# A change to a kernel

A Trainium2 kernel in raw Bass. Each change is traced through the code before it is run; then its result is given, and at the end why.

## The inputs

From the reference program:

~~~python
kernel_name = 'mk_perceiver_d1_seqx_r8_b6b185'
~~~

The reference program's inputs, by name, type and shape:

~~~text
x: float32 [16, 32, 512]
ctx_4096: float32 [16, 512, 512]
L0_xattn_W_lin1: float32 [64, 256]
L0_xattn_b_lin1: float32 [64]
L0_xattn_W_lin2: float32 [64, 256]
L0_xattn_b_lin2: float32 [64]
L0_xattn_W_conv1: float32 [32, 64]
L0_xattn_W_conv2: float32 [64, 64]
L0_xattn_W_conv3: float32 [32, 128]
L0_attn_norm_w: float32 [512]
L0_attn_in_proj_w: float32 [18560, 512]
L0_attn_conv_w: float32 [10240, 4]
L0_attn_conv_b: float32 [10240]
L0_attn_dt_bias: float32 [128]
L0_attn_A_log: float32 [128]
L0_attn_Dp: float32 [128]
L0_attn_gnorm_w: float32 [8192]
L0_attn_out_proj_w: float32 [512, 8192]
L0_ffn_w1q: float32 [1376, 128]
L0_ffn_a1: float32 [2, 512]
L0_ffn_b1: float32 [1376, 2]
L0_ffn_w3q: float32 [1376, 128]
L0_ffn_a3: float32 [2, 512]
L0_ffn_b3: float32 [1376, 2]
L0_ffn_w2q: float32 [512, 344]
L0_ffn_a2: float32 [2, 1376]
L0_ffn_b2: float32 [512, 2]
~~~

## The kernel

This version passes the check below. Parts that the changes do not touch are left out, as marked.

~~~python
from contextlib import ExitStack
import concourse.bass as bass
from concourse import mybir
F32 = mybir.dt.float32
F16 = mybir.dt.float16
BF16 = mybir.dt.bfloat16
I32 = mybir.dt.int32
ALU = mybir.AluOpType
ACT = mybir.ActivationFunctionType
X = mybir.AxisListType.X
B, S, D = 16, 32, 512
N = D
C = S
NT = N // 128
M = 4
K = 10
# ... lines 17 to 19 left out
PTS = 3
# ... lines 21 to 25 left out
GC = 32 * SUBS
# ... lines 27 to 29 left out
EPS = 1e-5
SLOPE = 0.2
HEADS, HD, GR, NST, TAPS = 128, 64, 8, 128, 4
INNER = HEADS * HD
TOK = B * S
TT = TOK // 128
DT = D // 128
CT_ = INNER // 128
TPG = CT_ // GR
FQ = 344
FR = 3
FP = -(-FQ // FR)
FQP = FR * FP
FFH = 4 * FQP + 128 - FP
# ... lines 44 to 67 left out
    def link(ins, wait=True):
        count[0] += 1
        ins.then_inc(sem, 1)
        if wait:
            eng.wait_ge(sem, count[0])
        return ins
    link.count = count
    return link
def keys_and_ranks(nc, io, scratch, rank, weights, latn, fixed):
    with ExitStack() as ctx:
        def sb(name, shape, dt=F32):
            return ctx.enter_context(nc.sbuf_tensor(name, shape, dt))
        used = []
        def sem(name):
            used.append(ctx.enter_context(nc.semaphore(name)))
            return used[-1]
# ... lines 84 to 92 left out
        mv = sb("mv", [128, 4, 2])
# ... lines 94 to 108 left out
        turn = sb("turn", [128, 2, 2, P64], I32)
# ... lines 110 to 114 left out
        ident = sb("ident_w", [128, 128])
# ... lines 116 to 119 left out
        both = sb("both", [128, 2, C])
# ... lines 121 to 139 left out
        var_ready = sem("var_ready")
# ... lines 141 to 149 left out
        turned = sem("w_turned")
# ... lines 151 to 160 left out
        rstd_ready = sem("rstd_ready")
# ... lines 162 to 210 left out
        def _(pe):
# ... lines 212 to 243 left out
            def column_sums(s):
                g = s // NS
                (curve, b), t = divmod(g, B), s % NS
                for e in range(2):
                    rows = less[:, t, :] if shared(g) and e else sign[:, t, e, :]
# ... lines 249 to 322 left out
        def _(dve):
# ... lines 324 to 399 left out
            v.tensor_scalar(mv[:, :, 1], mv[:, :, 1], EPS, None, ALU.add).then_inc(var_ready, 1)
# ... lines 401 to 406 left out
            for bit in range(BITS - 1, 0, -1):
                low = 2 ** bit - 1
# ... lines 409 to 438 left out
            dve.sem_inc(rstd_ready, 1)
# ... lines 440 to 474 left out
        def _(pool):
# ... lines 476 to 482 left out
                link(g.tensor_copy(W["bias"][:, :], raw[:, C + 128:C + 129]))
# ... lines 484 to 495 left out
            pool.wait_ge(rstd_ready, 1)
# ... lines 497 to 515 left out
def inverse_root(v, link, out, var, root, tmp):
    link(v.reciprocal(out, root))
    link(v.tensor_tensor(tmp, out, out, ALU.mult))
    link(v.tensor_tensor(tmp, tmp, var, ALU.mult))
    link(v.tensor_scalar(tmp, tmp, -0.5, 1.5, ALU.mult, ALU.add))
    return link(v.tensor_tensor(out, out, tmp, ALU.mult))
# ... lines 522 to 534 left out
def gather_windows(nc, io, scratch, layer, O, feats, runs, perm, rank, fixed):
    with ExitStack() as ctx:
        def sb(name, shape, dt=F32):
            return ctx.enter_context(nc.sbuf_tensor(name + layer, shape, dt))
        used = []
        def sem(name):
            used.append(ctx.enter_context(nc.semaphore(name + "_gw" + layer)))
            return used[-1]
        H2 = EXT // 2
        ident, rep, place = (fixed[name] for name in ("ident", "rep", "place"))
# ... lines 545 to 575 left out
        LATE = M * NT - HOT
# ... lines 577 to 582 left out
        def rows(tile, k, at, *dims):
# ... lines 584 to 638 left out
        def _(dve):
# ... lines 640 to 644 left out
            def step(k, at):
# ... lines 646 to 660 left out
                if at(1):
# ... lines 662 to 674 left out
                    v.tensor_tensor(flat[:, 0, 0:PTS * K, 0:2].rearrange("p (n j) r -> p n j r", n=PTS),
                                    rows(pext, k % 2, 0, (K, PTS), (1, K), (K * PTS, 2)),
                                    rows(cen, k, 0, (1, PTS), (0, K), (PTS, 2)), ALU.subtract).then_inc(q_v, 1)
# ... lines 678 to 713 left out
        def _(act):
            act.sem_inc(cen_ready, 2)
            act.wait_ge(rank_turned, 2)
            def distance(b, j):
                mt = HOT + j
                nc.scalar.activation(apart[:, j % 3, :], place[:, :], ACT.Abs,
                                     bias=minus_rank[:, bass.ds(b + perm[mt // NT] * B, 1), mt % NT])\
                    .then_inc(apart_ready, 1)
            def hots(b, h, j0, j1):
                if j0 == 0:
                    distance(b, 0)
                for j in range(j0, j1):
# ... lines 726 to 729 left out
                    nc.scalar.activation(onehot[:, h, HOT + j, :], apart[:, j % 3, :], ACT.Relu, scale=-1.0,
                                         bias=unit[:, :]).then_inc(late_hot, 1)
            def step(k, at):
                if at(0):
# ... lines 734 to 742 left out
                    nc.scalar.activation(t16[:, h, :], ptok[:, h, 0:NT * C], ACT.Copy).then_inc(t16_ready, 1)
# ... lines 744 to 770 left out
def window_attention(nc, io, scratch, layer, O, W, hmax, stat):
    T = B * GROUPS
# ... lines 773 to 781 left out
    with ExitStack() as ctx:
        def sb(name, shape, dt=F32):
            return ctx.enter_context(nc.sbuf_tensor(name + layer, shape, dt))
        def ps(name, shape):
            return ctx.enter_context(nc.psum_tensor(name + layer, shape, F32))
        used = []
        def sem(name):
            used.append(ctx.enter_context(nc.semaphore(name + "_wa" + layer)))
            return used[-1]
# ... lines 791 to 801 left out
        A = sb("Ap", [128, ND, GC])
# ... lines 803 to 824 left out
        turned = sem("turned_p")
# ... lines 826 to 875 left out
        def _(pe):
# ... lines 877 to 903 left out
            def mix(k, at):
                if at(5) and (k - 5) % SL == SL - 1:
# ... lines 906 to 920 left out
                    pe.wait_ge(turned, t + 1 + NA)
# ... lines 922 to 934 left out
        def _(dve):
# ... lines 936 to 943 left out
            dve.sem_inc(turned, NA)
            dve.sem_inc(hmax_done, 2)
            def step(k, at):
# ... lines 947 to 955 left out
                if at(4):
# ... lines 957 to 959 left out
                    v.transpose(AT[:, k5 % NA, :], A[:, k5 % ND, :]).then_inc(turned, 1)
# ... lines 961 to 973 left out
        def _(pool):
# ... lines 975 to 982 left out
            def step(k, at):
# ... lines 984 to 990 left out
                if at(3):
                    (t, _), p = at(3), (k - 3) % ND
                    pool.wait_ge(r_ready, t + 1)
                    pool.wait_ge(turned, t + 1 + NA - ND)
# ... lines 995 to 999 left out
        def _(act):
            act.dma_start(maskL[:, :], io["maskL"]).then_inc(const_in, 16)
            act.dma_start(maskR[:, :], io["maskR"]).then_inc(const_in, 16)
            for k in range(NQ // 2, NQ):
                for c in range(1, SEG):
                    nc.scalar.activation(wide(k, c), column(c), ACT.Copy).then_inc(wide_late, 1)
# ... lines 1006 to 1010 left out
            def step(k, at):
# ... lines 1012 to 1017 left out
                if at(1):
# ... lines 1019 to 1021 left out
                    nc.scalar.activation(like(Vs[:, kv % RV, :], O, O), blocks(p, 32, O), ACT.Copy).then_inc(vs_ready, 1)
                if at(6) and (k - 6) % SL == SL - 1:
                    (t, r), k6 = at(6), (k - 6) % U
                    q, p = pack(r, k6), k6 // SL % 2
                    rows = pH[:, p, 0:GC].rearrange("p (s x) -> p s x", x=32)[:, :, 0:PTS * K]
# ... lines 1027 to 1030 left out
                if at(2):
# ... lines 1032 to 1034 left out
                    nc.scalar.activation(valid(E[:, p, :]), valid(Dm[:, p, :]), ACT.Exp, scale=32.0 ** -0.5).then_inc(exped, 1)
# ... lines 1036 to 1043 left out
def windows_and_attention(nc, io, scratch, layer, O, feats, runs, perm, rank, fixed, W, hmax, stat, field):
    T = B * GROUPS
# ... lines 1046 to 1055 left out
    with ExitStack() as ctx:
        def sb(name, shape, dt=F32):
            return ctx.enter_context(nc.sbuf_tensor(name + layer, shape, dt))
        used = []
        def sem(name):
            used.append(ctx.enter_context(nc.semaphore(name + "_wa" + layer)))
            return used[-1]
        ident, rep, place = (fixed[name] for name in ("ident", "rep", "place"))
# ... lines 1064 to 1097 left out
        pH = ctx.enter_context(nc.psum_tensor("pH" + layer, [128, 2, 512], F32))
# ... lines 1099 to 1116 left out
        LATE = M * NT - HOT
# ... lines 1118 to 1135 left out
        turned = sem("turned_p")
# ... lines 1137 to 1143 left out
        def rows(tile, k, at, *dims):
# ... lines 1145 to 1235 left out
        def _(pool):
# ... lines 1237 to 1262 left out
            def step(k, at):
# ... lines 1264 to 1270 left out
                if at(3):
                    (t, _), p = at(3), (k - 3) % ND
                    pool.wait_ge(r_ready, t + 1)
                    pool.wait_ge(turned, t + 1 + NA - ND)
# ... lines 1275 to 1279 left out
        def _(dve):
# ... lines 1281 to 1285 left out
            dve.sem_inc(turned, NA)
            dve.sem_inc(hmax_done, 2)
            def gather_step(k, at):
# ... lines 1289 to 1303 left out
                if at(1):
# ... lines 1305 to 1317 left out
                    v.tensor_tensor(flat[:, 0, 0:PTS * K, 0:2].rearrange("p (n j) r -> p n j r", n=PTS),
                                    rows(pext, k % 2, 0, (K, PTS), (1, K), (K * PTS, 2)),
                                    rows(cen, k, 0, (1, PTS), (0, K), (PTS, 2)), ALU.subtract).then_inc(q_v, 1)
# ... lines 1321 to 1336 left out
            def turn(k, at):
                if at(4):
                    (t, r), k5 = at(4), (k - 4) % U
                    dve.wait_ge(probs, t + 1 + ND)
                    dve.wait_ge(mixed, pack(r, k5) + (RV - NA) // SL + 1)
                    v.transpose(AT[:, k5 % NA, :], A[:, k5 % ND, :]).then_inc(turned, 1)
# ... lines 1343 to 1362 left out
        def _(pe):
# ... lines 1364 to 1418 left out
            def mix(k, at):
                if at(5) and (k - 5) % SL == SL - 1:
# ... lines 1421 to 1433 left out
                    pe.wait_ge(turned, t + 1 + NA)
# ... lines 1435 to 1452 left out
        def _(act):
# ... lines 1454 to 1462 left out
            def distance(b, j):
                mt = HOT + j
                nc.scalar.activation(apart[:, j % 3, :], place[:, :], ACT.Abs,
                                     bias=minus_rank[:, bass.ds(b + perm[mt // NT] * B, 1), mt % NT])\
                    .then_inc(apart_ready, 1)
            def hots(b, h, j0, j1):
                if j0 == 0:
                    distance(b, 0)
                for j in range(j0, j1):
# ... lines 1472 to 1475 left out
                    nc.scalar.activation(onehot[:, h, HOT + j, :], apart[:, j % 3, :], ACT.Relu, scale=-1.0,
                                         bias=unit[:, :]).then_inc(late_hot, 1)
            def gather_step(k, at):
                if at(0):
# ... lines 1480 to 1488 left out
                    nc.scalar.activation(t16[:, h, :], ptok[:, h, 0:NT * C], ACT.Copy).then_inc(t16_ready, 1)
# ... lines 1490 to 1510 left out
            def step(k, at):
# ... lines 1512 to 1517 left out
                if at(1):
# ... lines 1519 to 1521 left out
                    nc.scalar.activation(like(Vs[:, kv % RV, :], O, O), blocks(p, 32, O), ACT.Copy).then_inc(vs_ready, 1)
                if at(6) and (k - 6) % SL == SL - 1:
                    (t, r), k6 = at(6), (k - 6) % U
                    q, p = pack(r, k6), k6 // SL % 2
                    rows = pH[:, p, 0:GC].rearrange("p (s x) -> p s x", x=32)[:, :, 0:PTS * K]
# ... lines 1527 to 1530 left out
                if at(2):
# ... lines 1532 to 1534 left out
                    nc.scalar.activation(valid(E[:, p, :]), valid(Dm[:, p, :]), ACT.Exp, scale=32.0 ** -0.5).then_inc(exped, 1)
# ... lines 1536 to 1544 left out
def instance_scales(v, link, dve, A, W, stat, part, mean, var, root, scale, shift, tmp, var_ready, root_ready):
    amax, bias = W["amax"][:, :], W["bias"][:, :]
# ... lines 1547 to 1551 left out
    v.tensor_scalar(var[:, :], var[:, :], amax, EPS, ALU.mult, ALU.add).then_inc(var_ready, 1)
    link(v.tensor_scalar(mean[:, :], part[:, 0, :], amax, bias, ALU.mult, ALU.add))
    link(v.tensor_scalar(mean[:, :], mean[:, :], -1.0, bias, ALU.mult, ALU.add))
    dve.wait_ge(root_ready, 1)
# ... lines 1556 to 1558 left out
def instance_norm(nc, io, scratch, layer, O, W, hmax, stat, w, latn):
    A = B * O // 128
    with ExitStack() as ctx:
        def sb(name, shape, dt=F32):
            return ctx.enter_context(nc.sbuf_tensor(name + layer, shape, dt))
        used = []
        def sem(name):
            used.append(ctx.enter_context(nc.semaphore(name + "_in" + layer)))
            return used[-1]
# ... lines 1568 to 1571 left out
        scale = sb("scale_i", [128, A])
        shift = sb("shift_i", [128, A])
        tmp = sb("tmp_i", [128, A])
        ph = ctx.enter_context(nc.psum_tensor("ph_i", [128, TT, 512], F32))
        var_ready = sem("var_ready_i")
        root_ready = sem("root_ready_i")
# ... lines 1578 to 1600 left out
        def _(act):
            act.wait_ge(var_ready, 1)
            nc.scalar.activation(root[:, :], var[:, :], ACT.Sqrt).then_inc(root_ready, 1)
# ... lines 1604 to 1608 left out
            for q in range(TT):
                act.wait_ge(joined, q + 1)
                nc.scalar.activation(latn[:, q, :], ph[:, q, :], ACT.Copy).then_inc(kept, 1)
# ... lines 1612 to 1628 left out
def join_features(nc, io, w, kept, f2, W, stat, x1, row):
    A = B * 2 * C // 128
    HQ = TT // 2
    with ExitStack() as ctx:
        def sb(name, shape, dt=F32):
            return ctx.enter_context(nc.sbuf_tensor(name, shape, dt))
        used = []
        def sem(name):
            used.append(ctx.enter_context(nc.semaphore(name)))
            return used[-1]
# ... lines 1639 to 1643 left out
        scale = sb("scale_j", [128, A])
        shift = sb("shift_j", [128, A])
        tmp_i = sb("tmp_i", [128, A])
        st = sb("st_j", [128, TT, 6])
        mv = sb("mv_j", [128, TT, 2])
# ... lines 1649 to 1654 left out
        tmp = sb("tmp_j", [128, TT])
# ... lines 1656 to 1666 left out
        var_ready = sem("var_ready_j")
        root_ready = sem("root_ready_j")
        rstd_ready = sem("rstd_ready_j")
# ... lines 1670 to 1691 left out
        def _(act):
# ... lines 1693 to 1699 left out
            for half in range(2):
                act.wait_ge(var_ready, half + 1)
                nc.scalar.activation(root[:, half * HQ:half * HQ + HQ], var[:, half * HQ:half * HQ + HQ], ACT.Sqrt)\
                    .then_inc(root_ready, 1)
                act.wait_ge(rstd_ready, half + 1)
                for q in range(half * HQ, half * HQ + HQ):
                    nc.scalar.activation(x1[:, q, :], ph[:, q, :], ACT.Identity, scale=rstd[:, q:q + 1],
                                         bias=back[:, q:q + 1]).then_inc(normed, 1)
# ... lines 1708 to 1710 left out
        def _(dve):
            v = nc.vector
            link = chain(dve, v_chain)
            def scales(half):
# ... lines 1715 to 1719 left out
                v.tensor_scalar(var[:, at], mv[:, at, 1], EPS, None, ALU.add).then_inc(var_ready, 1)
                dve.wait_ge(root_ready, half + 1)
                inverse_root(v, link, rstd[:, at], var[:, at], root[:, at], tmp[:, at])
                v.scalar_tensor_tensor(back[:, at], mv[:, at, 0], -1.0, rstd[:, at], ALU.mult, ALU.mult)\
                    .then_inc(rstd_ready, 1)
# ... lines 1725 to 1750 left out
            v.tensor_scalar(var1[:, 1, :], mv1[:, :, 1], 1.0 + EPS, EPS * EPS, ALU.mult, ALU.add).then_inc(var1_ready, 1)
            dve.wait_ge(root1_ready, 1)
            inverse_root(v, link, row[:, 1:3, :], var1[:, :, :], root1[:, :, :], tmp1[:, :, :])
def cross_attention(nc, io, scratch, x1, row):
    with ExitStack() as ctx:
        def sb(name, shape, dt=F32):
            return ctx.enter_context(nc.sbuf_tensor(name, shape, dt))
        rank = sb("rank", [128, M * B, NT])
        fixed = {"ident": sb("ident_g", [32, 32]), "rep": sb("rep", [32, 128]), "place": sb("place", [128, EXT], F16)}
# ... lines 1760 to 1764 left out
        for layer, O in (("1", C), ("2", 2 * C)):
            W = {n: sb(n + layer, [128, O], F16) for n in ("neigh_hi", "neigh_lo", "center")}
# ... lines 1767 to 1782 left out
def row_norm(nc, v, link, act_sqrt, src, dst, st, mv, tmp):
    for t in range(TT):
        link(v.bn_stats(st[:, t, :], src[:, t, :]))
        link(v.bn_aggr(mv[:, t, :], st[:, t, :]))
    root, rstd, rtmp = (tmp[:, i, :] for i in range(3))
    act_sqrt(v.tensor_scalar(mv[:, :, 1], mv[:, :, 1], EPS, None, ALU.add))
    inverse_root(v, link, rstd, mv[:, :, 1], root, rtmp)
    for t in range(TT):
        link(v.tensor_scalar(dst[:, t, :], src[:, t, :], mv[:, t, 0:1], rstd[:, t:t + 1],
                             ALU.subtract, ALU.mult))
def mamba_prepare(nc, io, scratch, P):
    NB = 2 * GR
    LATE = TAPS - 1
    with ExitStack() as ctx:
        def sb(name, shape, dt=F32):
            return ctx.enter_context(nc.sbuf_tensor(name, shape, dt))
        used = []
        def sem(name):
            used.append(ctx.enter_context(nc.semaphore(name)))
            return used[-1]
        ident = sb("ident_p", [128, 128])
# ... lines 1804 to 1813 left out
        sp_ = sb("sp", [128, 6, TOK])
# ... lines 1815 to 1817 left out
        W = sb("W_s", [128, 4, DT, 128])
# ... lines 1819 to 1822 left out
        pt = ctx.enter_context(nc.psum_tensor("pt_p", [128, 4, 512], F32))
        pr = ctx.enter_context(nc.psum_tensor("pr_p", [128, 4, 512], F32))
# ... lines 1825 to 1831 left out
        turned = sem("turned_h")
# ... lines 1833 to 1861 left out
        def _(sp):
            def weights(t):
                sp.dma_start(W[:, t % 4, :, :], io["in_proj"][2 * CT_ + channel(t)]).then_inc(t_in[t % 4], 16)
            sp.dma_start(ident[:, :], io["ident"]).then_inc(i_in, 16)
# ... lines 1866 to 1877 left out
        def _(act):
# ... lines 1879 to 1886 left out
            def tap(t):
# ... lines 1888 to 1891 left out
                nc.scalar.activation(cv[:, t % 2, :, :].rearrange("p b s -> p (b s)"), pr[:, t % 4, :], ACT.Identity,
                                     scale=taps[:, c + LATE:c + TAPS],
                                     bias=P["conv"][:, CT_ * 5 + c + TAPS:CT_ * 5 + c + TAPS + 1]).then_inc(tapped, 1)
# ... lines 1895 to 1905 left out
            for d in range(DT):
                act.wait_ge(hT_ready, d + 1)
                nc.scalar.activation(P["h16"][:, 0, d, :], P["hT"][:, d, :], ACT.Copy).then_inc(h_high, 1)
# ... lines 1909 to 1911 left out
            nc.scalar.activation(sp_[:, 2, :], sp_[:, 1, :], ACT.Exp, scale=-1.0).then_inc(exp_ready, 1)
# ... lines 1913 to 1923 left out
            for i in range(0, S, 2):
                act.wait_ge(seg_ready, i + 2)
                nc.scalar.activation(P["decay"][:, :, :, i:i + 2].rearrange("p q h i -> p i (q h)"),
                                     pr[:, i % 4:i % 4 + 2, :], ACT.Exp).then_inc(decay_ready, 2)
# ... lines 1928 to 1934 left out
        def _(dve):
# ... lines 1936 to 1958 left out
            for d in range(DT):
                dve.wait_ge(turned, d + 1)
                v.tensor_scalar(P["hT"][:, d, :], pt[:, d, :], nw[:, d:d + 1], None, ALU.mult).then_inc(hT_ready, 1)
# ... lines 1962 to 2016 left out
        def _(pe):
# ... lines 2018 to 2028 left out
            for d in range(DT):
# ... lines 2030 to 2032 left out
                last.then_inc(turned, 1)
# ... lines 2034 to 2038 left out
            for t in range(NB):
                if t == 0:
                    pe.wait_ge(h_split, DT)
# ... lines 2042 to 2072 left out
def mamba_mix(nc, io, scratch, P):
    T, U = CT_, TPG
    LATE = TAPS - 1
    with ExitStack() as ctx:
        def sb(name, shape, dt=F32):
            return ctx.enter_context(nc.sbuf_tensor(name, shape, dt))
        def ps(name, shape):
            return ctx.enter_context(nc.psum_tensor(name, shape, F32))
        used = []
        def sem(name):
            used.append(ctx.enter_context(nc.semaphore(name)))
            return used[-1]
        ident = sb("ident_m", [128, 128])
# ... lines 2086 to 2152 left out
        def _(sp):
# ... lines 2154 to 2170 left out
            sp.dma_start(ident[:, :], io["ident"]).then_inc(const_in, 16)
# ... lines 2172 to 2240 left out
        def _(act):
# ... lines 2242 to 2247 left out
            def step(k, at):
                if at(0):
# ... lines 2250 to 2254 left out
                    nc.scalar.activation(sg[:, k % 4, :], pG[:, :], ACT.Silu, scale=2.0 ** -10).then_inc(gate_silu, 1)
                if at(3):
# ... lines 2257 to 2259 left out
                    nc.scalar.activation(Wo16[:, k3 % 2, 0, :], Wo[:, k3 % 2, :], ACT.Copy,
                                         scale=2.0 ** 10).then_inc(wo_high, 1)
                    act.wait_ge(yg_ready, t + 5)
                    nc.scalar.activation(yw[:, k3 % 2, 0, :], yg[:, k3 % 2, :], ACT.Copy,
                                         scale=chan[:, 1, bass.ds(t, 1)]).then_inc(yw_high, 1)
                    act.wait_ge(sq_summed, t + 1)
                    nc.scalar.activation(sq[:, k3 % 2, :], yg[:, k3 % 2, :], ACT.Square).then_inc(sq_ready, 1)
                if at(4) and (k - 4) % U == U - 1:
# ... lines 2268 to 2270 left out
                    for q in range(TT):
                        nc.scalar.activation(raw_o[:, q, :], pO[:, q, :], ACT.Copy).then_inc(drained, 1)
                if at(0):
# ... lines 2274 to 2276 left out
                    nc.scalar.activation(cv[:, k % 2, :, :].rearrange("p b s -> p (b s)"), pX[:, :], ACT.Identity,
                                         scale=taps[:, bass.ds(t * 5 + TAPS - 1, 1)],
                                         bias=P["conv"][:, bass.ds(t * 5 + TAPS, 1)]).then_inc(tapped, 1)
# ... lines 2280 to 2283 left out
            def split_step(k, at):
                if at(0) and not (isinstance(at(0)[0], int) and at(0)[0] < 2):
                    t, r = at(0)
                    for i, raw, raw_in, used_mm in ((0, Wg, g_in, gate_mm), (1, Wh, h_in, hid_mm)):
                        act.wait_ge(raw_in[k % 2], loads(k, r))
                        act.wait_ge(used_mm, t + 1)
                        nc.scalar.activation(W16[:, i, k % 4, 0, :, :], raw[:, k % 2, :, :], ACT.Copy,
                                             scale=2.0 ** 10).then_inc(w_high, 1)
# ... lines 2292 to 2380 left out
        def _(pool):
# ... lines 2382 to 2384 left out
            def step(k, at):
# ... lines 2386 to 2394 left out
                if at(3):
                    (t, r), k3 = at(3), (k - 3) % U
                    pool.wait_ge(sq_ready, t + 3)
                    if k3 == 0:
                        if not (isinstance(r, int) and r == 0):
                            pool.wait_ge(ssq_mm, r)
                        nc.gpsimd.tensor_tensor(sqsum[:, 0, :], sq[:, 0, :], zero[:, :].to_broadcast([128, TOK]),
# ... lines 2402 to 2424 left out
def feed_forward(nc, io, scratch, P, out):
    with ExitStack() as ctx:
        def sb(name, shape, dt=F32):
            return ctx.enter_context(nc.sbuf_tensor(name, shape, dt))
        used = []
        def sem(name):
            used.append(ctx.enter_context(nc.semaphore(name)))
            return used[-1]
        HT = 4 * FR
        LR = 38
        EARLY = {7: (0, 0), 8: (1, 0), 9: (2, 0), 10: (0, 1), 11: (1, 1)}
        UP = 2.0 ** 10
        ident = sb("ident_f", [128, 128])
        w13 = sb("w13_f", [128, 2, FFH])
        W16 = sb("W16_f", [128, 2, 2, FFH], F16)
        w2 = sb("w2_f", [FP, FR, D])
        W2 = sb("W2_f", [FP, 2, FR, D], F16)
# ... lines 2442 to 2447 stand in the diff
        A2 = sb("A2_f", [FP, HT, 4], F16)
        b2 = sb("b2_f", [4, D])
        x2 = P["acc"]
# ... lines 2451 to 2461 stand in the diff
        u = sb("u_f", [FP, 2, TOK])
        u16 = sb("u16_f", [FP, 2, 2, TOK], F16)
        uf = sb("uf_f", [FP, FR, TOK])
        uf16 = sb("uf16_f", [FP, 2, FR, TOK], F16)
        res = sb("res_f", [128, TT, D])
        pt = ctx.enter_context(nc.psum_tensor("pt_f", [128, 2, 512], F32))
        pl = ctx.enter_context(nc.psum_tensor("pl_f", [128, 512], F32))
        pg = ctx.enter_context(nc.psum_tensor("pg_f", [128, 2, 512], F32))
        pu = ctx.enter_context(nc.psum_tensor("pu_f", [128, 2, 512], F32))
        pr = ctx.enter_context(nc.psum_tensor("pr_f", [128, 512], F32))
        i_in = sem("i_in_f")
        w_in = sem("w_in_f")
        a_in = sem("a_in_f")
        b_in = sem("b_in_f")
# ... lines 2476 to 2485 stand in the diff
        w_split = sem("w_split_f")
        b_high = sem("b_high_f")
        b_split = sem("b_split_f")
        w2_high = sem("w2_high_f")
# ... lines 2490 to 2495 stand in the diff
        u_ready = sem("u_ready_f")
        u_high = sem("u_high_f")
        u_split = sem("u_split_f")
        uf_ready = sem("uf_ready_f")
        uf_high = sem("uf_high_f")
        uf_split = sem("uf_split_f")
        la2_mm = sem("la2_mm")
        la2_ready = sem("la2_ready")
        out_mm = sem("out_mm_f")
        res_ready = sem("res_ready_f")
        stored = sem("stored_f")
# ... lines 2507 to 2514 stand in the diff
            return uf[:, n // 4, :] if n % 4 == 0 else u[:, n % 2, :]
        @block.sync
        def _(sp):
# ... lines 2518 to 2526 stand in the diff
            for q in range(TT):
                sp.wait_ge(res_ready, q + 1)
                sp.dma_start(out.rearrange("b s d -> (b s) d")[q * 128:(q + 1) * 128, :], res[:, q, :])\
                    .then_inc(stored, 16)
# ... lines 2531 to 2548 stand in the diff
                    act.wait_ge(u_ready, n - 1)
                nc.scalar.activation(sg[:, n % 2, :], pg[0:FP, n % 2, :], ACT.Silu, scale=1.0 / UP).then_inc(silued, 1)
                act.wait_ge(u_ready, n + 1)
# ... lines 2552 to 2557 stand in the diff
            act.wait_ge(uf_ready, 3 * FR)
            nc.scalar.activation(uf16[:, 0, FR - 1, :], uf[:, FR - 1, :], ACT.Copy).then_inc(uf_high, 1)
        @block.vector
# ... lines 2561 to 2598 stand in the diff
                dve.wait_ge(silued, n + 1)
                if n >= 2:
                    dve.wait_ge(u_split, n - 1)
                    dve.wait_ge(u_high, n - 1)
                    dve.wait_ge(uf_ready, 3 * ((n - 2) // 4) + (n - 2) % 4)
                v.scalar_tensor_tensor(u_of(n), sg[:, n % 2, :], 1.0 / UP, pu[0:FP, n % 2, :], ALU.mult, ALU.mult)\
                    .then_inc(u_ready, 1)
                dve.wait_ge(u_high, n + 1)
                if n >= 2:
# ... lines 2608 to 2613 stand in the diff
                    r = n // 4 - 1
                    dve.wait_ge(uf_high, r + 1)
                    v.tensor_tensor(uf16[:, 1, r, :], uf[:, r, :], uf16[:, 0, r, :], ALU.subtract).then_inc(uf_split, 1)
            dve.wait_ge(uf_high, FR)
            v.tensor_tensor(uf16[:, 1, FR - 1, :], uf[:, FR - 1, :], uf16[:, 0, FR - 1, :], ALU.subtract)\
                .then_inc(uf_split, 1)
            dve.wait_ge(la2_mm, HT)
            v.tensor_scalar(la2[:, :], pl[0:4, :], 0.5, None, ALU.mult).then_inc(la2_ready, 1)
            for q in range(TT):
                dve.wait_ge(out_mm, q + 1)
                v.scalar_tensor_tensor(res[:, q, :], out_of(q), 1.0 / UP, x2[:, q, :],
# ... lines 2625 to 2631 left out
                        pool.wait_ge(u_high, n)
                        pool.wait_ge(u_split, n)
                    else:
                        pool.wait_ge(uf_ready, 3 * (n // 4) + n % 4 - 1)
                    nc.gpsimd.tensor_tensor(uf[:, n // 4, :], uf[:, n // 4, :], u[:, n % 2, :], ALU.add)\
                        .then_inc(uf_ready, 1)
# ... lines 2638 to 2651 stand in the diff
            def low_rank(n):
                pe.wait_ge(u_high, n + 1)
                nc.tensor.matmul(pl[0:4, :], A2[:, (n % 4) * FR + n // 4, :], u16[:, n % 2, 0, :],
                                 start=n == 0, stop=n == HT - 1)
                pe.wait_ge(u_split, n + 1)
                nc.tensor.matmul(pl[0:2, :], A2[:, (n % 4) * FR + n // 4, 0:2], u16[:, n % 2, 1, :],
                                 start=False, stop=n == HT - 1, skip_group_check=True).then_inc(la2_mm, 1)
            def passes(n):
                c = ((n % 4) * FR + n // 4) * FP
                for p_, i in ((pg, 0), (pu, 1)):
                    pe.wait_ge(w_split, i + 1)
                    for a, b in ((0, 0), (0, 1), (1, 0)):
                        nc.tensor.matmul(p_[:, n % 2, :], W16[:, i, a, c:c + 128], X16[:, b, :],
                                         start=a + b == 0, stop=False)
            def adapters(n):
                c = ((n % 4) * FR + n // 4) * FP
                for p_, i in ((pg, 0), (pu, 1)):
                    last = nc.tensor.matmul(p_[:, n % 2, :], B16[32 * i:32 * i + 6, c:c + 128],
                                            L16[32 * i:32 * i + 6, :], start=False, stop=True)
                last.then_inc(gu_mm, 1)
            def piece(q, r):
                pe.wait_ge(uf_split, r + 1)
                for a, b in ((0, 0), (0, 1), (1, 0)):
                    nc.tensor.matmul(out_of(q), uf16[:, a, r, q * 128:(q + 1) * 128], W2[:, b, r, :],
                                     start=r + a + b == 0, stop=False)
            pe.wait_ge(x_split, 1)
            passes(0)
            passes(1)
            pe.wait_ge(la_ready, 1)
            pe.wait_ge(b_split, 1)
# ... lines 2682 to 2705 left out
def program(nc, io, scratch, out):
    with ExitStack() as ctx:
        def sb(name, shape):
            return ctx.enter_context(nc.sbuf_tensor(name, shape, F32))
        P = {"acc": sb("acc", [128, TT, D]), "row": sb("row", [128, 3, TT])}
        cross_attention(nc, io, scratch, P["acc"], P["row"])
        with ExitStack() as mctx:
            def msb(name, shape, dt=F32):
                return mctx.enter_context(nc.sbuf_tensor(name, shape, dt))
            P["hT"] = msb("hT", [128, DT, TOK])
            P["h16"] = msb("h16", [128, 2, DT, TOK], F16)
# ... lines 2717 to 2719 left out
            P["W16"] = msb("W16", [128, 2, 4, 2, DT, 128], F16)
# ... lines 2721 to 2724 left out
def constants():
    import numpy as np
    c = {}
    c["idx"] = ((np.arange(B * N) % N).reshape(128, -1) / 512.0).astype(np.float16)
    unit = np.zeros((32, 2), np.float16)
    unit[4::8, 0] = [-2.0 ** 15, -2.0 ** 15, -2.0 ** -10, -2.0 ** -10]
    unit[0::8, 1] = [2.0 ** 15, 2.0 ** 15, 2.0 ** -10, 2.0 ** -10]
    c["units"] = np.tile(np.repeat(unit, 2, 1).view(np.float32), (4, 1))
    c["ident"] = np.eye(128, dtype=np.float32)
    c["rep"] = np.tile(np.eye(C, dtype=np.float32), (1, M))
    e = np.arange(EXT)
    lead = np.where(e < LEAD * K, np.minimum(e % K, e // K + LEAD), -1)
    place = np.where(e < (LEAD + 1) * K, lead, np.minimum(e - (LEAD + 1) * K, N - 1))
    c["place"] = np.tile(place.astype(np.float16), (128, 1))
    x = np.arange(32)
    batch, tok = np.arange(128) // S, np.arange(128)
    same = batch[:, None] == batch[None, :]
    upto = (tok % S)[:, None] <= np.arange(S)[None, :]
    later = (same & (tok[:, None] > tok[None, :]))[:, None, :] & upto[:, :, None]
    c["later"] = np.where(later, 0x3F80, 0).astype(np.uint16)
    c["causal"] = (same & (tok[:, None] <= tok[None, :])).astype(np.float32)
    row = np.arange(38) % 32
    mid, low = row // 2 == 1, row // 2 == 2
    c["rows"] = np.stack([mid, 1 - 2.0 * mid, 1024.0 * low, 1 - 2.0 * low], 1).astype(np.float32)
    c["maskL"] = np.array([[1024.0 * (i % 32 // K == n) * (n < PTS) for i in range(128)] for n in range(128)], np.float16)
    c["maskR"] = np.tile(np.array([-1024.0 * (x // K != n) * (n < PTS) for n in range(128)], np.float16), (1, SUBS))
    return c
def kernel(**inputs):
    import numpy as np
    import concourse.bacc as bacc
    from concourse.bass_utils import run_bass_kernel_spmd as run
    nc = bacc.Bacc("TRN2", target_bir_lowering=False, num_devices=1)
    a = {k: np.asarray(v) for k, v in inputs.items()}
# ... lines 2758 to 2761 left out
    for n in "12":
# ... lines 2763 to 2765 left out
        arrays["convT" + n] = np.tile(convT, (1, 128 // convT.shape[1]))
    w = a["L0_xattn_W_conv3"].T
    wide3 = np.zeros((128, 5, 128), np.float32)
    wide3[:, 4, :] = np.eye(128)
# ... lines 2770 to 2775 left out
    arrays["in_proj"] = w.reshape(-1, 128, DT, 128).transpose(0, 3, 2, 1)
    arrays["out_proj"] = a["L0_attn_out_proj_w"].T.reshape(CT_, 128, D)
    arrays["norm_w"] = a["L0_attn_norm_w"].reshape(DT, 128).T
    arrays["head_par"] = np.stack([a["L0_attn_dt_bias"], a["L0_attn_A_log"]], 1)
    taps = np.concatenate([a["L0_attn_conv_w"], a["L0_attn_conv_b"][:, None]], 1)
    arrays["conv"] = taps.reshape(-1, 128, TAPS + 1).transpose(1, 0, 2).reshape(128, -1)
    arrays["chan"] = np.stack([np.repeat(a["L0_attn_Dp"], HD).reshape(CT_, 128).T,
                               a["L0_attn_gnorm_w"].reshape(CT_, 128).T], 1)
    def wide(m):
        parts = np.zeros((m.shape[0], 4, FQP), np.float32)
        parts[:, :, :FQ] = m.reshape(m.shape[0], 4, FQ)
        return np.concatenate([parts.reshape(m.shape[0], 4 * FQP), np.zeros((m.shape[0], 128 - FP), np.float32)], 1)
    arrays["w1"], arrays["w3"] = wide(a["L0_ffn_w1q"].T), wide(a["L0_ffn_w3q"].T)
    w2 = np.concatenate([a["L0_ffn_w2q"].T, np.zeros((FQP - FQ, D), np.float32)])
    arrays["w2"] = w2.reshape(FR, FP, D).transpose(1, 0, 2)
    gap = np.zeros((26, D), np.float32)
    arrays["a13"] = np.concatenate([a["L0_ffn_a1"]] * 3 + [gap] + [a["L0_ffn_a3"]] * 3)\
        .reshape(38, DT, 128).transpose(2, 1, 0)
    b1, b3 = wide(a["L0_ffn_b1"].T), wide(a["L0_ffn_b3"].T)
    arrays["b13"] = np.concatenate([b1] * 3 + [np.zeros((26, FFH), np.float32)] + [b3] * 3)
    arrays["b2"] = np.concatenate([a["L0_ffn_b2"].T] * 2)
    arrays["a2"] = wide(a["L0_ffn_a2"])[:, :4 * FQP].reshape(2, 4 * FR, FP).transpose(2, 1, 0)
    arrays.update(constants())
    arrays = {k: np.ascontiguousarray(v) for k, v in arrays.items()}
    io = {k: nc.dram_tensor("in_" + k, v.shape, mybir.dt.from_np(v.dtype), kind="ExternalInput").ap()
          for k, v in arrays.items()}
# ... lines 2802 to 2812 left out
~~~

## The check

Each version is built for the chip and then run in the instruction-level simulator with its race detector on. The run must end, and the outputs must be finite and agree with the reference within bounds. A version can fail by a data race, a semaphore race, a deadlock, NaN or inf, wrong values, a read of memory that it has not written, or a refusal by the build. The simulator fills memory that was never written with NaN and refuses most reads of bytes that still belong to an earlier tile.

## Change 1, to the kernel above

~~~diff
--- before.py
+++ after.py
@@ -2442,6 +2442,7 @@
         a13 = sb("a13", [128, DT, LR])
         b13 = sb("b13_f", [LR, FFH])
         bh = sb("bh_f", [LR, FFH], F16)
+        bl = sb("bl_f", [LR, FFH])
         B16 = sb("B16_f", [LR, FFH], F16)
         rows = sb("rows_f", [LR, 4])
         a2 = sb("a2_f", [FP, HT, 2])
@@ -2451,11 +2452,10 @@
         xn = sb("xn_f", [128, TT, D])
         st = sb("st_f", [128, TT, 6])
         mv = sb("mv_f", [128, TT, 2])
-        tmp = sb("tmp_f", [128, 3, TT])
+        tmp = sb("tmp_f", [128, 4, TT])
         xT = sb("xT_f", [128, DT, TOK])
-        xf = sb("xf_f", [128, TOK])
         X16 = sb("X16_f", [128, 2, TOK], F16)
-        lh = sb("lh_f", [LR, 2, TOK])
+        lh = sb("lh_f", [LR, TOK])
         L16 = sb("L16_f", [LR, TOK], F16)
         la2 = sb("la2_f", [4, TOK])
         sg = sb("sg_f", [FP, 2, TOK])
@@ -2476,10 +2476,13 @@
         w2_in = sem("w2_in_f")
         var_ready = sem("var_ready_f")
         root_ready = sem("root_ready_f")
-        xn_ready = sem("xn_ready_f")
+        rstd_ready = sem("rstd_ready_f")
+        xn_even = sem("xn_even_f")
+        xn_odd = sem("xn_odd_f")
         turned = sem("turned_f")
-        xT_ready = sem("xT_ready_f")
-        xf_ready = sem("xf_ready_f")
+        xT_even = sem("xT_even_f")
+        xT_odd = sem("xT_odd_f")
+        xf_mm = sem("xf_mm_f")
         x_high = sem("x_high_f")
         x_split = sem("x_split_f")
         w_high = sem("w_high_f")
@@ -2490,6 +2493,7 @@
         w2_split = sem("w2_split_f")
         a2_split = sem("a2_split_f")
         la_mm = sem("la_mm")
+        la_high = sem("la_high")
         la_ready = sem("la_ready")
         gu_mm = sem("gu_mm")
         silued = sem("silued_f")
@@ -2507,8 +2511,10 @@
         v_chain = sem("v_chain_f")
         ctx.callback(clear, nc, used)
         block = ctx.enter_context(nc.Block())
-        def turned_to(d):
-            return pt[:, d, :] if d < 2 else pu[:, d - 2, :]
+        def turned_to(t):
+            return pt[:, t, :] if t < 2 else pu[:, t - 2, :]
+        def of(t):
+            return slice(t * 128, (t + 1) * 128)
         def out_of(q):
             return (pt[:, 0, :], pt[:, 1, :], pr[:, :], pg[:, 0, :])[q]
         def u_of(n):
@@ -2518,9 +2524,6 @@
             sp.dma_start(ident[:, :], io["ident"]).then_inc(i_in, 16)
             sp.dma_start(w13[:, 0, :], io["w1"]).then_inc(w_in, 16)
             sp.dma_start(w13[:, 1, :], io["w3"]).then_inc(w_in, 16)
-            sp.dma_start(a13[:, :, :], io["a13"]).then_inc(a_in, 16)
-            sp.dma_start(rows[:, :], io["rows"]).then_inc(b_in, 16)
-            sp.dma_start(b13[:, :], io["b13"]).then_inc(b_in, 16)
             sp.dma_start(a2[:, :, :], io["a2"]).then_inc(w2_in, 16)
             sp.dma_start(w2[:, :, :], io["w2"]).then_inc(w2_in, 16)
             sp.dma_start(b2[:, :], io["b2"]).then_inc(w2_in, 16)
@@ -2531,18 +2534,33 @@
             sp.wait_ge(stored, 16 * TT)
         @block.scalar
         def _(act):
+            act.dma_start(a13[:, :, :], io["a13"]).then_inc(a_in, 16)
+            act.dma_start(rows[:, :], io["rows"]).then_inc(b_in, 16)
+            act.dma_start(b13[:, :], io["b13"]).then_inc(b_in, 16)
+            def turn(t):
+                act.wait_ge(turned, t + 1)
+                nc.scalar.activation(xT[:, :, of(t)], turned_to(t).rearrange("p (d n) -> p d n", d=DT), ACT.Copy)\
+                    .then_inc(xT_odd, 1)
             act.wait_ge(var_ready, 1)
             nc.scalar.activation(tmp[:, 0, :], mv[:, :, 1], ACT.Sqrt).then_inc(root_ready, 1)
+            act.wait_ge(rstd_ready, 1)
+            for t in (1, 3):
+                nc.scalar.activation(xn[:, t, :], x2[:, t, :], ACT.Identity, scale=tmp[:, 1, t:t + 1],
+                                     bias=tmp[:, 3, t:t + 1]).then_inc(xn_odd, 1)
             act.wait_ge(w_in, 32)
             nc.scalar.activation(W16[:, 0, 0, :], w13[:, 0, :], ACT.Copy, scale=UP).then_inc(w_high, 1)
+            turn(1)
+            turn(3)
             nc.scalar.activation(W16[:, 1, 0, :], w13[:, 1, :], ACT.Copy, scale=UP).then_inc(w_high, 1)
+            act.wait_ge(xf_mm, TT)
+            nc.scalar.activation(X16[:, 0, :], pr[:, :], ACT.Copy).then_inc(x_high, 1)
             act.wait_ge(b_in, 32)
+            nc.scalar.activation(bl[:, :], b13[:, :], ACT.Copy, scale=rows[:, 2:3]).then_inc(b_high, 1)
             nc.scalar.activation(bh[:, :], b13[:, :], ACT.Copy, scale=UP).then_inc(b_high, 1)
-            act.wait_ge(xf_ready, 1)
-            nc.scalar.activation(X16[:, 0, :], xf[:, :], ACT.Copy).then_inc(x_high, 1)
+            act.wait_ge(la_mm, 1)
+            nc.scalar.activation(L16[:, :], pl[0:LR, :], ACT.Copy, scale=0.5).then_inc(la_high, 1)
             act.wait_ge(w2_in, 48)
             nc.scalar.activation(A2[:, :, 0:2], a2[:, :, :], ACT.Copy, scale=UP).then_inc(w2_high, 1)
-            nc.scalar.activation(W2[:, 0, :, :], w2[:, :, :], ACT.Copy, scale=UP).then_inc(w2_high, 1)
             for n in range(HT):
                 act.wait_ge(gu_mm, n + 1)
                 if n >= 2:
@@ -2552,6 +2570,8 @@
                 if n >= 2:
                     act.wait_ge(la2_mm, n - 1)
                 nc.scalar.activation(u16[:, n % 2, 0, :], u_of(n), ACT.Copy).then_inc(u_high, 1)
+                if n == 1:
+                    nc.scalar.activation(W2[:, 0, :, :], w2[:, :, :], ACT.Copy, scale=UP).then_inc(w2_high, 1)
                 if n % 4 == 1 and n >= 4:
                     act.wait_ge(uf_ready, 3 * (n // 4))
                     nc.scalar.activation(uf16[:, 0, n // 4 - 1, :], uf[:, n // 4 - 1, :], ACT.Copy).then_inc(uf_high, 1)
@@ -2561,38 +2581,36 @@
         def _(dve):
             v = nc.vector
             link = chain(dve, v_chain)
-            def act_sqrt(ins):
-                ins.then_inc(var_ready, 1)
-                dve.wait_ge(root_ready, 1)
-            row_norm(nc, v, link, act_sqrt, x2, xn, st, mv, tmp)
-            dve.sem_inc(xn_ready, 1)
-            for d in range(DT):
-                dve.wait_ge(turned, d + 1)
-                v.tensor_copy(xT[:, d, :], turned_to(d)).then_inc(xT_ready, 1)
-                if d:
-                    dve.wait_ge(xT_ready, d + 1)
-                    last = v.tensor_tensor(xf[:, :], xT[:, 0, :] if d == 1 else xf[:, :], xT[:, d, :], ALU.add)
-                    if d < DT - 1:
-                        link(last)
-            last.then_inc(xf_ready, 1)
+            for t in range(TT):
+                link(v.bn_stats(st[:, t, :], x2[:, t, :]))
+                link(v.bn_aggr(mv[:, t, :], st[:, t, :]))
+            v.tensor_scalar(mv[:, :, 1], mv[:, :, 1], EPS, None, ALU.add).then_inc(var_ready, 1)
+            dve.wait_ge(root_ready, 1)
+            inverse_root(v, link, tmp[:, 1, :], mv[:, :, 1], tmp[:, 0, :], tmp[:, 2, :])
+            v.scalar_tensor_tensor(tmp[:, 3, :], mv[:, :, 0], -1.0, tmp[:, 1, :], ALU.mult, ALU.mult).then_inc(rstd_ready, 1)
+            for t in (0, 2):
+                v.tensor_scalar(xn[:, t, :], x2[:, t, :], mv[:, t, 0:1], tmp[:, 1, t:t + 1],
+                                ALU.subtract, ALU.mult).then_inc(xn_even, 1)
             def low(i):
                 dve.wait_ge(w_high, i + 1)
                 v.scalar_tensor_tensor(W16[:, i, 1, :], w13[:, i, :], UP, W16[:, i, 0, :],
                                        ALU.mult, ALU.subtract).then_inc(w_split, 1)
+            def turn(t):
+                dve.wait_ge(turned, t + 1)
+                v.tensor_copy(xT[:, :, of(t)], turned_to(t).rearrange("p (d n) -> p d n", d=DT)).then_inc(xT_even, 1)
+            turn(0)
+            turn(2)
             low(0)
+            low(1)
             dve.wait_ge(x_high, 1)
-            v.tensor_tensor(X16[:, 1, :], xf[:, :], X16[:, 0, :], ALU.subtract).then_inc(x_split, 1)
-            low(1)
+            v.tensor_tensor(X16[:, 1, :], pr[:, :], X16[:, 0, :], ALU.subtract).then_inc(x_split, 1)
+            dve.wait_ge(b_high, 2)
+            v.scalar_tensor_tensor(B16[:, :], bh[:, :], rows[:, 3:4], bl[:, :], ALU.mult, ALU.add).then_inc(b_split, 1)
             dve.wait_ge(la_mm, 1)
-            link(v.tensor_scalar(lh[:, 0, :], pl[0:LR, :], 0.5, None, ALU.mult))
-            link(v.tensor_copy(L16[:, :], lh[:, 0, :]))
-            link(v.tensor_scalar(lh[:, 1, :], L16[:, :], rows[:, 1:2], None, ALU.mult))
-            v.scalar_tensor_tensor(L16[:, :], lh[:, 0, :], rows[:, 0:1], lh[:, 1, :], ALU.mult, ALU.add)\
-                .then_inc(la_ready, 1)
-            dve.wait_ge(b_high, 1)
-            link(v.tensor_scalar(bh[:, :], bh[:, :], rows[:, 3:4], None, ALU.mult))
-            v.scalar_tensor_tensor(B16[:, :], b13[:, :], rows[:, 2:3], bh[:, :], ALU.mult, ALU.add).then_inc(b_split, 1)
-            dve.wait_ge(w2_high, 2)
+            link(v.tensor_scalar(lh[:, :], pl[0:LR, :], rows[:, 0:1], 0.5, ALU.mult, ALU.mult))
+            dve.wait_ge(la_high, 1)
+            v.scalar_tensor_tensor(L16[:, :], L16[:, :], rows[:, 1:2], lh[:, :], ALU.mult, ALU.add).then_inc(la_ready, 1)
+            dve.wait_ge(w2_high, 1)
             v.scalar_tensor_tensor(A2[:, :, 2:4], a2[:, :, :], UP, A2[:, :, 0:2], ALU.mult, ALU.subtract)\
                 .then_inc(a2_split, 1)
             for n in range(HT):
@@ -2608,6 +2626,7 @@
                     dve.wait_ge(la2_mm, n - 1)
                 v.tensor_tensor(u16[:, n % 2, 1, :], u_of(n), u16[:, n % 2, 0, :], ALU.subtract).then_inc(u_split, 1)
                 if n == 3:
+                    dve.wait_ge(w2_high, 2)
                     v.scalar_tensor_tensor(W2[:, 1, :, :], w2[:, :, :], UP, W2[:, 0, :, :], ALU.mult, ALU.subtract)\
                         .then_inc(w2_split, 1)
                 if n % 4 == 1 and n >= 4:
@@ -2638,14 +2657,22 @@
         @block.tensor
         def _(pe):
             pe.wait_ge(i_in, 16)
-            pe.wait_ge(xn_ready, 1)
-            for d in range(DT):
-                for t in range(TT):
-                    last = nc.tensor.transpose(turned_to(d)[:, t * 128:(t + 1) * 128], xn[:, t, d * 128:(d + 1) * 128],
-                                               ident[:, :])
+            for t in range(TT):
+                if t % 2 == 0:
+                    pe.wait_ge(xn_even, t // 2 + 1)
+                else:
+                    pe.wait_ge(xn_odd, t // 2 + 1)
+                for d in range(DT):
+                    last = nc.tensor.transpose(turned_to(t)[:, of(d)], xn[:, t, d * 128:(d + 1) * 128], ident[:, :])
                 last.then_inc(turned, 1)
+            for t in range(TT):
+                for d in range(DT):
+                    last = nc.tensor.matmul(pr[:, of(t)], xn[:, t, d * 128:(d + 1) * 128], ident[:, :],
+                                            start=d == 0, stop=d == DT - 1)
+                last.then_inc(xf_mm, 1)
             pe.wait_ge(a_in, 16)
-            pe.wait_ge(xT_ready, DT)
+            pe.wait_ge(xT_even, TT // 2)
+            pe.wait_ge(xT_odd, TT // 2)
             for d in range(DT):
                 last = nc.tensor.matmul(pl[0:LR, :], a13[:, d, :], xT[:, d, :], start=d == 0, stop=d == DT - 1)
             last.then_inc(la_mm, 1)
~~~

### Trace

1. Hunks in order.
- Buffers: adds `bl` [38, FFH] fp32; `tmp` grows to 4 rows; `xf` is dropped; `lh` loses a dimension.
- Semaphores: `xn_ready`, `xT_ready`, `xf_ready` go. `rstd_ready`, `xn_even`, `xn_odd`, `xT_even`, `xT_odd`, `xf_mm`, `la_high` come.
- `turned_to` is indexed by token tile; `of(t)` is new.
- SP loses the `a13`, `rows`, `b13` loads; ACT issues them.
- ACT gains odd normalization, odd turns, `bl` and the `L16` copy. X16 high is read from `pr`, and the `W2` high copy moves to n == 1.
- DVE inlines the norm, does the even tiles, reorders `low(1)`, and rewrites the X16, B16 and L16 work. It waits `w2_high` 1, then 2 at n == 3.
- PE transposes per token tile and sums `xf` into `pr`.

2. Space. FP = 115, FQP = 345, FFH = 1393. `bl` adds 5572 bytes; `xf` and half of `lh` return 4096; `tmp` adds 16. Growth is 1492 bytes per partition. The printed feed_forward buffers come to about 111 KB, with `acc` 8 KB beside them, so the growth is small. PSUM is unchanged at 2+1+2+2+1 = 8 banks.

3. Statistics on DVE. Each `bn_stats` and `bn_aggr` is linked. The EPS add increments `var_ready`; ACT's Sqrt waits for it and increments `root_ready`, which DVE waits for before `inverse_root`. Every step there is linked, including the last write of `tmp[:, 1, :]`. Does the write of `tmp[:, 3, :]` read a stale rstd, the same-engine hazard the Trainium skill's Vector page warns about? The closing link's wait prevents it. The even `tensor_scalar` reads `tmp[:, 1]` and `mv`, both already waited for.

4. Odd tiles on ACT. `act.wait_ge(rstd_ready, 1)` follows completion of `tmp[:, 3, :]`, itself issued after `tmp[:, 1, :]` completed. The result x·rstd − mean·rstd equals the old formula up to rounding. Scale and bias are [128, 1] SBUF operands. Tiles 1 and 3 are written by ACT, 0 and 2 by DVE, so the slices are disjoint.

5. Transposes. PE waits `xn_even` 1, `xn_odd` 1, `xn_even` 2, `xn_odd` 2 for t = 0..3. Each semaphore has one incrementing engine. Banks: pt0, pt1, pu0, pu1. For t = 2, d = 3, columns 384:512 of pu0 receive the transpose of `xn[:, 2, 384:512]`. Viewing the bank as "p (d n)" and storing it to `xT[:, :, 256:384]` puts d block 3 at `xT[:, 3, 256:384]`, which is the old layout. Each bank is read by one engine: DVE reads pt0 and pu0 at `turned` 1 and 3, ACT reads pt1 and pu1 at 2 and 4. PE is by then in another bank.

6. The sum. `nc.tensor.matmul(pr[:, of(t)], xn[:, t, ...], ident, start=d == 0, stop=d == DT - 1)` gives xn-block.T @ I, accumulated over d: the former `xf`. Does t = 1's start destroy t = 0's columns? Per the Trainium skill's PSUM page it clears written-bits over the bank, not data, and group 0 has finished accumulating. ACT reads only at `xf_mm` 4. DVE reads `pr` only after `x_high`, so the two reads of that bank are ordered. Its subtraction has one PSUM input. PE's later use of `pr` through `out_of(2)` comes after `wait_ge(x_split, 1)`.

7. Reuse of pt and pu. PE waits `xT_even` 2 and `xT_odd` 2 before the a13 products, and `passes` follows, so every turning read has finished. `xn` is not overwritten.

8. Bias factor. ACT waits `b_in` 32, both loads in full, before `bl` and `bh`. DVE waits `b_high` 2. B16 = bh·(1−2·low) + 1024·low·b13: low rows give the residue, other rows give bh. The old values agree. `rows` has landed before DVE uses it, through that chain.

9. L16. ACT copies 0.5·pl into fp16 and increments `la_high`. DVE links `lh = pl·mid·0.5`, waits `la_high`, then forms L16·(1−2·mid) + lh. Middle rows give the residue, others the high part, matching the old result. In-place L16 uses identical patterns.

10. Can `pl` be read by both engines together? ACT and DVE both wait `la_mm` 1, and nothing orders ACT's copy against DVE's `tensor_scalar`: the wait for `la_high` is placed after DVE's read. The Trainium skill counts ScalarE and VectorE reads of one bank × quadrant as a collision. As a memory access pair, though, both are reads, and neither value depends on order. By timing, DVE first runs B16 over 1393 columns after `b_high` 2, about 1.5 µs, while ACT goes from `bh` straight to a 512-column copy of about 0.6 µs. If `la_mm` has come by then, ACT ends before DVE reaches `pl`. If `la_mm` comes late, they overlap. This remains open: an unordered read pair, certain in the code, whose detection is uncertain.

11. Reuse of `pl`. `pe.wait_ge(la_ready, 1)` follows DVE's L16 instruction, which comes after the `lh` link and `la_high`; both reads are finished before `low_rank` overwrites `pl[0:4]`.

12. Progress. ACT: Sqrt, odd tiles, W16[0], turns, W16[1], X16, bl, bh, L16. DVE finishes even tiles before waiting on `turned`, then low(0), low(1), `x_high`, `b_high`, `la_mm`, `la_high`. PE reaches `xf_mm` and `la_mm` needing only tiles, turns and the `ident` and `a13` loads. No wait points backwards.

13. W2 move. A2 is the first `w2_high` increment, so DVE's wait of 1 covers it; `a2` landed under `w2_in` 48. At n == 1 ACT writes W2 high; DVE at n == 3 waits `w2_high` 2 before reading it. The first `uf_split` comes at n = 5, after W2 low. PE's own wait for W2 is in left-out lines, but `w2_split` keeps its place in DVE's stream.

14. Removed names do not appear in printed remaining lines. Weighing: values, counts and orders close. The riskiest new access is the concurrent read of `pl` in step 10; its later overwrite closes at `wait_ge(la_ready, 1)`, but the read pair itself has no closing line. The forecast is a pass, with a reported bank conflict on `pl` as the main alternative.

Verdict before the run: it passes the check (chance of passing: 70 in 100).

### Result

The version failed with a data race.

~~~text
PsumBankConflict: PSUM bank conflict (core 0): Activation READ(pl_f) and the earlier DVE READ(pl_f) both use PSUM bank 2, partitions 0-31, and nothing orders them: the earlier instruction is DVE instruction #3371 and engine Activation is only synchronized with DVE instructions through #3366.
Prior Instruction I-15141 : DVE TensorScalarPtr wait:S[la_mm]>=1 out=[dt.float32@lh_f_set:[[512, 38], [1, 512]]] in=[dt.float32@pl_f_set:[[512, 38], [1, 512]], dt.float32@rows_f_set:[[4, 38], [1, 1]], 0.5] op0=AluOpType.mult reverse0=False op1=AluOpType.mult reverse1=False apply_transpose=False is_tensor_scalar_addr=False is_scalar_tensor_tensor=False is_tensor_tensor_scan=False negate_second_output=False  update:S[v_chain_f]++1
Current Instruction I-15017 : ACT Activation wait:S[la_mm]>=1 out=[dt.float16@L16_f_set:[[512, 38], [1, 512]]] in=[dt.float32@pl_f_set:[[512, 38], [1, 512]], 0, 0.5, 0] func=ActivationFunctionType.Copy  update:S[la_high]++1
~~~

## Trying a fix

Step 10 found this: Activation I-15017 is its `L16` copy, DVE I-15141 (#3371) its `lh` product, both held only by `la_mm`, in PSUM bank 2. ACT knows DVE through #3366 only. DVE's existing `la_high` wait must precede its read; no new semaphore is needed.

~~~diff
--- before.py
+++ after.py
@@ -2608,6 +2608,6 @@
             v.scalar_tensor_tensor(B16[:, :], bh[:, :], rows[:, 3:4], bl[:, :], ALU.mult, ALU.add).then_inc(b_split, 1)
             dve.wait_ge(la_mm, 1)
+            dve.wait_ge(la_high, 1)
             link(v.tensor_scalar(lh[:, :], pl[0:LR, :], rows[:, 0:1], 0.5, ALU.mult, ALU.mult))
-            dve.wait_ge(la_high, 1)
             v.scalar_tensor_tensor(L16[:, :], L16[:, :], rows[:, 1:2], lh[:, :], ALU.mult, ALU.add).then_inc(la_ready, 1)
             dve.wait_ge(w2_high, 1)
~~~

With the wait moved up, DVE reads `pl` only after ACT's copy has completed, and `la_ready` still follows both reads before PE overwrites the bank. ACT reaches `la_high` without needing any DVE step after this wait, so no cycle arises, and counts and space are unchanged. The reads of `pr` are already ordered by `x_high`. The remaining risk is a second fault hidden behind the first, perhaps around the moved `W2` split or a left-out wait. Chance of passing: 85 in 100.

The patched version passed the check.

The run confirms that the patched version, with `dve.wait_ge(la_high, 1)` ahead of the `lh` product, passes the whole check; it was not run on a chip. The patch cures the fault, since ACT's copy has completed before DVE reads `pl`. It fixes the order of those two reads and keeps the rest of the change.

## Why change 1 failed

The deciding rule is the PSUM page's, which step 10 cites: two engines must not access one bank × 32-partition quadrant at once, reads against reads included. A run on a chip would be at risk whenever the reads overlap: the page measured `PSUM_COLLISION`, and colliding reads mostly returned wrong data. Before the change, DVE alone read `pl` in the la pass and made `L16` from `lh`.

The trace in hindsight. Step 10 found the exact pair and cited the right rule, then set it aside: "As a memory access pair, though, both are reads, and neither value depends on order." By the same page the values do depend on the two reads being ordered, because colliding readers mostly get wrong data and a ScalarE read against a VectorE read is a measured error case. The step also weighed durations of 1.5 µs and 0.6 µs. Durations order nothing, and the step itself granted that a late `la_mm` makes the reads overlap.

Step 5 gave each turning bank one reader, and step 6 named `x_high` as the wait between the two readers of `pr`. Step 10 asked the same of `pl` and found no such wait, which should have ended the matter: ACT's copy of `pl` waits on no DVE work later than `turn(2)`, and in the failing version DVE's `la_high` wait follows its read. Step 14 then wrote "values, counts and orders close", which is false for this pair, and let an access with "no closing line" stand under a forecast of a pass. The growth of 1492 bytes in step 2 and the overwrite argument of step 11 hold.

To carry over. When a change hands part of a PSUM evacuation to a second engine, look for a wait, direct or through other engines, that orders the two engines' accesses to that bank and quadrant, reads against reads included. A shared wait on the producer does not order them, and estimated durations do not either.
